# A change to a kernel

A Trainium2 kernel in Tile for eight cores. Each change is traced through the code before it is run; then its result is given, and at the end why.

## The inputs

From the reference program:

~~~python
kernel_name = 'mk_adaln_d1_jaxref_r4_8c4886'
_drawn_inputs = setup_float32
def setup_float32(seed: int=0):
    np.random.seed(seed)
    _w = jnp.asarray
    def _L0_attn_setup():
        import jax, jax.numpy as jnp
        import numpy as np
        B, S, D = (4, 512, 256)
        key = jax.random.key(0)
        k1, k2 = jax.random.split(key)
        x = jax.random.normal(k1, (B, S, D), dtype=jnp.float32)
        W = jax.random.normal(k2, (2 * D, D), dtype=jnp.float32) * 0.02
        return {'x': x, 'W': W}
    _L0_attn_in = _L0_attn_setup()
    def _L0_ffn_setup():
        import jax, jax.numpy as jnp
        import numpy as np
        H = 256
        I = 128
        E = 32
        TOP_K = 6
        N_GROUP = 8
        TOPK_GROUP = 4
        SCALE = 2.5
        N_SHARED = 2
        SI = I * N_SHARED
        B, S = (2, 256)
        key = jax.random.key(0)
        ks = jax.random.split(key, 8)
        x = jax.random.normal(ks[0], (B, S, H), jnp.float32)
        gate_weight = jax.random.normal(ks[1], (E, H), jnp.float32) * 0.02
        e_score_correction_bias = jax.random.normal(ks[2], (E,), jnp.float32) * 0.01
        experts_gate_up = jax.random.normal(ks[3], (E, 2 * I, H), jnp.float32) * 0.02
        experts_down = jax.random.normal(ks[4], (E, H, I), jnp.float32) * 0.02
        shared_gate_w = jax.random.normal(ks[5], (SI, H), jnp.float32) * 0.02
        shared_up_w = jax.random.normal(ks[6], (SI, H), jnp.float32) * 0.02
        shared_down_w = jax.random.normal(ks[7], (H, SI), jnp.float32) * 0.02
        return {'x': x, 'gate_weight': gate_weight, 'e_score_correction_bias': e_score_correction_bias, 'experts_gate_up': experts_gate_up, 'experts_down': experts_down, 'shared_gate_w': shared_gate_w, 'shared_up_w': shared_up_w, 'shared_down_w': shared_down_w}
    _L0_ffn_in = _L0_ffn_setup()
    _L0_c = _w((lambda *s: np.random.randn(*s).astype(np.float32) * 0.05)(8, 256))
    _L0_wmod = _w((lambda *s: np.random.randn(*s).astype(np.float32) * 0.05)(256, 6 * 256) * 256 ** (-0.5))
    _d = {'L0_attn_x': _L0_attn_in['x'], 'L0_attn_W': _L0_attn_in['W'], 'L0_ffn_gate_weight': _L0_ffn_in['gate_weight'], 'L0_ffn_e_score_correction_bias': _L0_ffn_in['e_score_correction_bias'], 'L0_ffn_experts_gate_up': _L0_ffn_in['experts_gate_up'], 'L0_ffn_experts_down': _L0_ffn_in['experts_down'], 'L0_ffn_shared_gate_w': _L0_ffn_in['shared_gate_w'], 'L0_ffn_shared_up_w': _L0_ffn_in['shared_up_w'], 'L0_ffn_shared_down_w': _L0_ffn_in['shared_down_w'], 'L0_c': _L0_c, 'L0_wmod': _L0_wmod}
    _x0 = _d['L0_attn_x']
    _d['L0_attn_x'] = jax.random.normal(jax.random.fold_in(jax.random.key(0), 1), (8, 512, 256), dtype=_x0.dtype)
    del _x0
    return _d
def setup_float32(seed=0):
    import zlib
    import numpy as np
    out = dict(_drawn_inputs(seed))
    spreads = {}
    factors = {'L0_ffn_gate_weight': 8.0,
     'L0_ffn_e_score_correction_bias': 8.0,
     'L0_ffn_experts_gate_up': 8.0,
     'L0_ffn_experts_down': 8.0,
     'L0_ffn_shared_gate_w': 8.0,
     'L0_ffn_shared_up_w': 8.0,
     'L0_ffn_shared_down_w': 8.0}
    for name, (base, spread) in spreads.items():
        noise = np.random.default_rng([zlib.crc32(name.encode()), seed]).standard_normal(out[name].shape)
        drawn = base * np.exp(spread * noise) if base else spread * noise
        out[name] = jnp.asarray(drawn.astype(out[name].dtype))
    for name, factor in factors.items():
        out[name] = (out[name] * factor).astype(out[name].dtype)
    return out
def setup_inputs():
    return {k: jnp.asarray(v).astype(jnp.bfloat16) for k, v in setup_float32(0).items()}
~~~

## The kernel

This version passes the check below.

~~~python
import contextlib
from concourse import mybir
import concourse.bass as bass
from concourse.masks import make_identity
ACT = mybir.ActivationFunctionType
OP = mybir.AluOpType
AX = mybir.AxisListType
bf = mybir.dt.bfloat16
f32 = mybir.dt.float32
hf = mybir.dt.float16
P = 128
D = 256
E = 32
NT = 4
EC = 8
TICK0 = 8600 % 3413
WARM = 160
POOL_UNITS = (1, 3, 5, 7, 9)
XN = hf
NUDGE = {
    190: 0.5, 207: -4, 230: -4, 235: -4, 268: -40, 282: 2, 286: 20, 293: 4, 340: 40, 344: 40, 722: 2, 734: 1, 744:
    -2, 749: -1, 754: -1, 764: 2, 774: -2, 779: -2,
}
SLACK = 350
FILLER = 1000
HOP = 200
class Ps:
    def __init__(self, pool, shape, dt, tag):
        self.args, self.tag, self.opened, self.t = (pool, shape, dt), tag, False, None
    def __call__(self):
        if self.t is None:
            pool, shape, dt = self.args
            self.t = pool.tile(shape, dt, name=self.tag, tag=self.tag)
        return self.t
class Op:
    def __init__(self, eng, dur, fn, prio, lat):
        self.eng, self.dur, self.fn, self.rank, self.prio, self.lat = eng, dur, fn, prio, prio, lat
        self.users, self.opens, self.ps = [], [], set()
class Plan:
    def __init__(self, slots):
        self.ops, self.writer, self.readers, self.slots = [], {}, {}, dict(slots)
    def op(self, eng, dur, fn, r=(), w=(), prio=0, lat=HOP):
        o = Op(eng, dur, fn, prio, lat)
        deps = set()
        for k in r:
            deps.add(self.writer[k])
            if isinstance(k, Ps):
                deps.update(x for x in self.readers.get(k, ()) if x.eng != eng)
        for k in w:
            if k in self.writer:
                deps.add(self.writer[k])
            deps.update(self.readers.get(k, ()))
        for k in r:
            self.readers.setdefault(k, []).append(o)
        for k in w:
            self.writer[k], self.readers[k] = o, []
        for k in (*r, *w):
            if isinstance(k, Ps) and k not in o.ps:
                o.ps.add(k)
                if not k.opened:
                    k.opened = True
                    o.opens.append(k)
        deps.discard(o)
        o.deps = deps
        for d in deps:
            d.users.append(o)
        o.idx = len(self.ops)
        o.prio += NUDGE.get(o.idx, 0)
        self.ops.append(o)
        return o
    def simulate(self, ops, reserved):
        ids = set(map(id, ops))
        left = {id(o): sum(id(d) in ids for d in o.deps) for o in ops}
        at = {id(o): 0 for o in ops}
        ps_left = {}
        for o in ops:
            for k in o.ps:
                ps_left[k] = ps_left.get(k, 0) + 1
        slots, free, freeing, started, log = dict(self.slots), {}, [], set(), []
        ready = [o for o in ops if not left[id(o)]]
        moe, t, cols = False, 0, {}
        def pe_rate(t):
            k = (t + TICK0) // 3413
            if cols.get(k - 1, 0) < 3060:
                return 0.833
            return 0.417 if cols.get(k - 2, 0) < 3060 else 0.513
        def duration(o):
            return o.dur * pe_rate(t) if o.eng == "PE" else o.dur
        def in_the_way(o):
            end = t + duration(o)
            for s, p in reserved.get(o.eng, ()):
                if t < s < end - SLACK and id(p) not in started and p is not o and p.prio < o.prio:
                    return s
            for p in ready:
                if p.eng == o.eng and p.prio < min(o.prio, 10) and t < at[id(p)] < end - SLACK:
                    return at[id(p)]
            return None
        while len(log) < len(ops):
            for f in [f for f in freeing if f[0] <= t]:
                freeing.remove(f)
                slots[f[1]] += 1
            nxt, best = [f[0] for f in freeing], None
            for o in sorted(ready, key=lambda o: (at[id(o)] if o.eng == "DMA" else o.prio, o.idx)):
                when = max(at[id(o)], free.get(o.eng, 0))
                if when > t:
                    nxt.append(when)
                    continue
                if any(slots[k.tag] < 1 for k in o.opens):
                    continue
                s = in_the_way(o)
                if s is not None:
                    nxt.append(s)
                    continue
                best = o
                break
            if best is None:
                t = min(x for x in nxt if x > t)
                continue
            o = best
            ready.remove(o)
            if o.rank >= FILLER and moe:
                log.append((t, None))
                for u in o.users:
                    left[id(u)] -= 1
                    if not left[id(u)]:
                        ready.append(u)
                continue
            moe = moe or 100 <= o.rank < FILLER
            started.add(id(o))
            for k in o.opens:
                slots[k.tag] -= 1
            dur = duration(o)
            if o.eng == "PE":
                k = int((t + TICK0) // 3413)
                cols[k] = cols.get(k, 0) + o.dur
            end = t + dur
            log.append((t, o))
            free[o.eng] = end
            for u in o.users:
                if id(u) not in ids:
                    continue
                at[id(u)] = max(at[id(u)], end if u.eng == o.eng == "PE" else end + o.lat)
                left[id(u)] -= 1
                if not left[id(u)]:
                    ready.append(u)
            for k in o.ps:
                ps_left[k] -= 1
                if not ps_left[k]:
                    freeing.append((end + HOP, k.tag))
        return log
    def run(self, urgent):
        need, todo = set(), [o for o in self.ops if o.rank < urgent]
        while todo:
            o = todo.pop()
            if o not in need:
                need.add(o)
                todo.extend(o.deps)
        reserved = {}
        for t, o in self.simulate([o for o in self.ops if o in need], {}):
            if o and o.rank < urgent:
                reserved.setdefault(o.eng, []).append((t, o))
        for t, o in self.simulate(self.ops, reserved):
            if o and o.fn:
                o.fn()
def input_shard_spec():
    a = ("core_a", "core_b", "hbm")
    return {"L0_attn_x": (a, None, None), "L0_c": (a, None)}
def kernel(tc, ins, outs):
    nc = tc.nc
    x = ins["L0_attn_x"][:]
    W = ins["L0_attn_W"][:]
    gw = ins["L0_ffn_gate_weight"][:]
    eb = ins["L0_ffn_e_score_correction_bias"][:]
    gu = ins["L0_ffn_experts_gate_up"][:].flatten_outer_dims()
    dn = ins["L0_ffn_experts_down"][:].flatten_outer_dims()
    sg = ins["L0_ffn_shared_gate_w"][:]
    su = ins["L0_ffn_shared_up_w"][:]
    sd = ins["L0_ffn_shared_down_w"][:]
    cvec = ins["L0_c"][:]
    wmod = ins["L0_wmod"][:]
    out = outs[0]
    EN = mybir.EngineType
    V, S, G, T = nc.vector, nc.scalar, nc.gpsimd, nc.tensor
    with (
        tc.sbuf_pool(name="cst", bufs=1) as cst,
        tc.sbuf_pool(name="wrk", bufs=2) as wrk,
        tc.psum_pool(name="ps", bufs=6) as pp,
        tc.psum_pool(name="pacc", bufs=2) as pacc,
        tc.tile_pool(name="dram", bufs=1, space=bass.MemoryType.DRAM) as dpool,
        tc.manual_schedule(engines={EN.PE, EN.Activation, EN.DVE, EN.Pool, EN.SP}),
    ):
        plan = Plan({"ps": 6, "acc": 1})
        op = plan.op
        def pst(shape, dt=f32):
            return Ps(pp, shape, dt, "ps")
        def sb(shape, dt, name):
            return cst.tile(shape, dt, name=name)
        def act_t(n, scaled=False):
            return 50 + 0.84 * n + (187 if scaled else 0)
        op("wz", 500, None, w=["wz"])
        def load(key, at, o, i, tr=False):
            if tr:
                nc.sync.dma_start_transpose(out=o, in_=i)
            else:
                nc.sync.dma_start(out=o, in_=i)
            op("load " + key, at, None, w=[key], lat=0)
        xs = [sb([P, 2, D], bf, f"xs{h}") for h in range(2)]
        ccol = sb([P, 2], bf, "ccol")
        wm = [sb([P, 2, 768], bf, f"wm{h}") for h in range(2)]
        wk = sb([P, 2, D], bf, "wk")
        wvT = sb([P, 2, D], bf, "wvT")
        gwT = sb([P, 2, E], bf, "gwT")
        eb_b = sb([P, E], bf, "eb_b")
        sgT = sb([P, 2, D], bf, "sgT")
        suT = sb([P, 2, D], bf, "suT")
        sdT = sb([P, 2, D], bf, "sdT")
        guT = [sb([P, 2, EC * 256], bf, f"guT{k}") for k in range(E // EC)]
        dnT = [sb([P, 1, EC * 256], bf, f"dnT{k}") for k in range(E // EC)]
        xr = x[0].rearrange("(h t p) d -> h p t d", p=P, h=2)
        wr = wmod.rearrange("(k p) (h n) -> h p k n", p=P, h=2)
        load("xs0", 2420, xs[0][:], xr[0])
        with nc.allow_non_contiguous_dma(reason="one vector of 256"):
            load("c", 2550, ccol[:], cvec[0].rearrange("(k p) -> p k", p=P))
        load("wm0", 3970, wm[0][:], wr[0])
        load("xs1", 4360, xs[1][:], xr[1])
        load("wk", 4760, wk[:], W[0:D, :].rearrange("(k p) n -> p k n", p=P))
        load("wvT", 5700, wvT[:], W[D : 2 * D, :], True)
        load("wm1", 6370, wm[1][:], wr[1])
        load("sgT", 7300, sgT[:], sg, True)
        load("suT", 7760, suT[:], su, True)
        load("gwT", 8500, gwT[:], gw, True)
        load("eb", 9000, eb_b[:], eb.unsqueeze(0).to_broadcast([P, E]))
        def dma(eng, dur, lat, dma_dur, done, fn, key, r=(), prio=0):
            op(eng, dur, fn, r=r, w=["issue " + key], prio=prio, lat=lat)
            op("DMA", dma_dur, None, r=["issue " + key], w=[key], prio=prio, lat=done)
        def load_tr(key, o, i, cols, prio, r=()):
            d = {512: 1154, 2048: 2072, 4096: 3864}[cols]
            dma(
                "SP", d, 1182 - d, 448 * cols / 512, 950,
                lambda: nc.sync.dma_start_transpose(out=o, in_=i), key, r, prio,
            )
        op("SP", 7400, None, w=["head"], prio=-1)
        def load_gu(k, prio):
            load_tr(f"gu{k}", guT[k][:], gu[k * EC * 256 : (k + 1) * EC * 256, :], 4096, prio, ["head"])
        def load_dn(k, prio):
            load_tr(f"dn{k}", dnT[k][:], dn[k * EC * 256 : (k + 1) * EC * 256, :], 2048, prio, ["head"])
        load_gu(0, 50)
        load_gu(1, 51)
        load_tr("sdT", sdT[:], sd, 512, 52, ["head"])
        load_gu(2, 53)
        load_gu(3, 54)
        load_dn(0, 55)
        wz = sb([P, P], bf, "wz")
        V.memset(wz[:], 0.0)
        mhalf = sb([P, 4], f32, "mhalf")
        V.memset(mhalf[:], -0.5)
        eps = sb([P, 1], f32, "eps")
        V.memset(eps[:], 1e-5)
        one = sb([P, 1], f32, "one")
        V.memset(one[:], 1.0)
        dum = sb([P, 1], f32, "dum")
        V.memset(dum[:], 0.0)
        dum2 = sb([P, 1], f32, "dum2")
        S.preload_act_table_set("natural_log_exp_and_others")
        S.activation(dum2[:], dum[:], ACT.Exp)
        identf = sb([P, P], f32, "identf")
        make_identity(nc, identf[:])
        identh = sb([P, P], hf, "identh")
        V.tensor_copy(identh[:], identf[:])
        identb = sb([P, P], bf, "identb")
        V.tensor_copy(identb[:], identf[:])
        cmask = sb([P, P], bf, "cmask")
        G.memset(cmask[:], 0.0)
        G.affine_select(
            out=cmask[:], in_=cmask[:], compare_op=OP.is_ge, fill=-1e30, base=0,
            pattern=[[-1, P]], channel_multiplier=1,
        )
        zi = sb([P, E], mybir.dt.int32, "zi")
        G.iota(zi[:], pattern=[[1, E]], base=0, channel_multiplier=0)
        zt = sb([P, E], f32, "zt")
        V.tensor_scalar(zt[:], zi[:], -1e-30, None, OP.mult)
        acc_ps = [Ps(pacc, [P, 2, D], f32, "acc")] + [Ps(pacc, [P, 1, D], f32, "acc") for _ in range(2)]
        acc_ps[0]()
        warm = acc_ps[1]()
        acc_ps[1].opened = True
        for _ in range(WARM):
            op(
                "PE", P, lambda: T.matmul(warm[:, 0, 0:P], lhsT=wz[:], rhs=wz[:], start=True, stop=True),
                r=["wz"], w=["fill"], prio=FILLER,
            )
        ce = sb([P, 2], f32, "ce")
        cr = sb([P, 2], f32, "cr")
        cs = sb([P, 2], hf, "cs")
        op("ACT", 95, lambda: S.activation(ce[:], ccol[:], ACT.Exp, scale=-1.0), r=["c"], w=["ce"])
        op("DVE", 70, lambda: V.tensor_scalar(ce[:], ce[:], 1.0, None, OP.add), r=["ce"], w=["ce"])
        op("DVE", 85, lambda: V.reciprocal(cr[:], ce[:]), r=["ce"], w=["cr"])
        op("DVE", 70, lambda: V.tensor_tensor(cs[:], cr[:], ccol[:], OP.mult), r=["cr", "c"], w=["cs"])
        mod = [sb([P, 6], f32, f"mod{h}") for h in range(2)]
        c1 = [sb([P, 2], f32, f"c1{h}") for h in range(2)]
        gp = [sb([P, 2], f32, f"gp{h}") for h in range(2)]
        gn = [sb([P, 2], f32, f"gn{h}") for h in range(2)]
        gcl = sb([P, 2], f32, "gcl")
        g16 = [sb([P, 2], hf, f"g16{h}") for h in range(2)]
        grow = [sb([P, D], f32, f"grow{h}") for h in range(2)]
        def modulation(h, prio, prio2):
            mps = pst([P, 6])
            def mm():
                for m in range(6):
                    for k in range(2):
                        T.matmul(
                            mps()[:, m : m + 1], lhsT=wm[h][:, k, m * P : (m + 1) * P], rhs=cs[:, k : k + 1],
                            start=(k == 0), stop=(k == 1),
                        )
            op("PE", 390 if h == 0 else 700, mm, r=[f"wm{h}", "cs"], w=[mps], prio=prio)
            op("ACT", 60, lambda: S.copy(mod[h][:], mps()[:]), r=[mps], w=[f"mod{h}"], prio=prio)
            op(
                "ACT", 150, lambda: S.activation(c1[h][:], mps()[:, 2:4], ACT.Identity, bias=one[:]),
                r=[mps], w=[f"c1{h}"], prio=prio,
            )
            g = mod[h][:, 4:6]
            lo, hi = f"lo{h}", f"hi{h}"
            def dve(fn, r, w):
                op("DVE", 70, fn, r=r, w=[w], prio=prio2)
            dve(lambda: V.tensor_scalar(gp[h][:], g, 0.25, None, OP.max), [f"mod{h}"], hi)
            dve(lambda: V.tensor_scalar(gn[h][:], g, -0.25, None, OP.min), [f"mod{h}"], lo)
            dve(lambda: V.scalar_tensor_tensor(gp[h][:], g, 0.0, gp[h][:], OP.is_ge, OP.mult), [hi], hi)
            dve(lambda: V.scalar_tensor_tensor(gn[h][:], g, 0.0, gn[h][:], OP.is_lt, OP.mult), [lo], lo)
            dve(lambda: V.tensor_tensor(g16[h][:], gp[h][:], gn[h][:], OP.add), [lo, hi], f"g16{h}")
            if h == 0:
                dve(lambda: V.tensor_tensor(gcl[:], gp[h][:], gn[h][:], OP.add), [lo, hi], "gcl")
            rps = pst([P, D])
            def row():
                for j in range(2):
                    T.matmul(
                        rps()[:, j * P : (j + 1) * P], lhsT=g16[h][:, j : j + 1].to_broadcast([P, P]),
                        rhs=identh[:], start=True, stop=True,
                    )
            op("PE", 256, row, r=[f"g16{h}"], w=[rps], prio=prio2)
            op("ACT", 264, lambda: S.copy(grow[h][:], rps()[:]), r=[rps], w=[f"grow{h}"], prio=prio2)
        hT = [[sb([P, 2 * P], hf, f"hT{h}{j}") for j in range(2)] for h in range(2)]
        qT = [[sb([P, 2 * P], hf, f"qT{h}{j}") for j in range(2)] for h in range(2)]
        vv = [sb([P, 2, D], hf, f"vv{h}") for h in range(2)]
        res = [sb([P, 2, D], f32, f"res{h}") for h in range(2)]
        x1 = [sb([P, D], f32, f"x1{t}") for t in range(NT)]
        h2T = [sb([P, 2, 2 * P], hf, f"h2T{h}") for h in range(2)]
        dg = sb([P, 2, P], hf, "dg")
        ebf = sb([P, E], f32, "ebf")
        def stats(src, keys, tag, prio):
            n = len(src)
            mv = sb([P, n, 2], f32, "mv" + tag)
            ve = sb([P, n], f32, "ve" + tag)
            rs = sb([P, n, 1], f32, "rs" + tag)
            for i in range(n):
                st = sb([P, 6], f32, f"st{tag}{i}")
                op("DVE", 335, lambda i=i, st=st: V.bn_stats(st[:], src[i]), r=[keys[i]], w=[f"st{tag}{i}"], prio=prio)
            for i in range(n):
                st = f"st{tag}{i}"
                op(
                    "DVE", 75, lambda i=i, st=st: V.bn_aggr(mv[:, i, :], st_tiles[st][:]),
                    r=[st], w=[f"mv{tag}{i}"], prio=prio,
                )
            if tag in ("a0", "a1", "b0"):
                op(
                    "ACT", 95, lambda: S.activation(ve[:], mv[:, :, 1], ACT.Ln, bias=eps[:]),
                    r=[f"mv{tag}{i}" for i in range(n)], w=["ve" + tag], prio=prio, lat=30,
                )
                op(
                    "ACT", 95, lambda: S.activation(rs[:, :, 0], ve[:], ACT.Exp, scale=-0.5),
                    r=["ve" + tag], w=["rs" + tag], prio=prio,
                )
            else:
                op(
                    "DVE", 70, lambda: V.tensor_scalar(ve[:], mv[:, :, 1], 1e-5, None, OP.add),
                    r=[f"mv{tag}{i}" for i in range(n)], w=["ve" + tag], prio=prio,
                )
                op(
                    "POOL", 505 if n == 1 else 664, lambda: G.tensor_tensor(rs[:, :, 0], ve[:], mhalf[:, 0:n], OP.pow),
                    r=["ve" + tag], w=["rs" + tag], prio=prio,
                )
            return mv, rs
        st_tiles = {}
        _sb = sb
        def sb(shape, dt, name):
            st_tiles[name] = _sb(shape, dt, name)
            return st_tiles[name]
        def group(h, prio):
            tiles = (2 * h, 2 * h + 1)
            kx = f"xs{h}"
            mv, rs = stats([xs[h][:, i, :] for i in range(2)], [kx, kx], f"a{h}", prio)
            hT_ps = [pst([P, 2 * P], hf) for j in range(2)]
            for i in range(2):
                xh = sb([P, D], hf, f"xh{h}{i}")
                xe, xd, X = ("DVE", 256, V)
                op(
                    xe, xd,
                    lambda i=i, xh=xh, X=X: X.tensor_scalar(
                        xh[:], xs[h][:, i, :], mv[:, i, 0:1], rs[:, i, :], OP.subtract, OP.mult
                    ),
                    r=[f"rsa{h}"], w=[f"xh{h}{i}"], prio=prio,
                )
                def tr(i=i, xh=xh):
                    for j in range(2):
                        T.transpose(hT_ps[j]()[:, i * P : (i + 1) * P], xh[:, j * P : (j + 1) * P], identh[:])
                op("PE", 256, tr, r=[f"xh{h}{i}"], w=hT_ps, prio=prio)
            op(
                "ACT", 451,
                lambda: S.activation(
                    hT[h][0][:], hT_ps[0]()[:], ACT.Identity, bias=mod[0][:, 0:1], scale=c1[0][:, 0:1]
                ),
                r=[hT_ps[0], "c10"], w=[f"hT{h}0"], prio=prio,
            )
            op(
                "DVE", 319,
                lambda: V.tensor_scalar(hT[h][1][:], hT_ps[1]()[:], c1[0][:, 1:2], mod[0][:, 1:2], OP.mult, OP.add),
                r=[hT_ps[1], "c10"], w=[f"hT{h}1"], prio=prio,
            )
            hk = [f"hT{h}0", f"hT{h}1"]
            for j in range(2):
                q = pst([P, 2 * P])
                def q_mm(j=j, q=q):
                    for k in range(2):
                        T.matmul(
                            q()[:], lhsT=wk[:, k, j * P : (j + 1) * P], rhs=hT[h][k][:], start=(k == 0), stop=(k == 1)
                        )
                op("PE", 512, q_mm, r=[*hk, "wk"], w=[q], prio=prio)
                if j == 1 or h == 1:
                    op(
                        "ACT", 264, lambda j=j, q=q: S.copy(qT[h][j][:], q()[:]), r=[q], w=[f"qT{h}{j}"], prio=prio
                    )
                else:
                    op("DVE", 331, lambda q=q: V.tensor_copy(qT[h][0][:], q()[:]), r=[q], w=[f"qT{h}0"], prio=prio)
            s_ps = []
            for t in tiles:
                nk = t + 1
                s = pst([P, nk * P])
                s_ps.append(s)
                def s_mm(t=t, nk=nk, s=s):
                    T.matmul(
                        s()[:, t * P : nk * P], lhsT=identb[:], rhs=cmask[:], start=True, stop=False,
                        skip_group_check=True,
                    )
                    for k in range(2):
                        for hh in range((nk + 1) // 2):
                            w = min(2, nk - 2 * hh) * P
                            lo = 2 * hh * P
                            T.matmul(
                                s()[:, lo : lo + w], lhsT=qT[h][k][:, (t % 2) * P : (t % 2 + 1) * P],
                                rhs=hT[hh][k][:, 0:w], start=False,
                                stop=(k == 1 and hh == (nk + 1) // 2 - 1), skip_group_check=True,
                            )
                op("PE", 128 + 256 * nk, s_mm, r=["hT00", "hT01", *hk, f"qT{h}0", f"qT{h}1"], w=[s], prio=prio)
            nm = sb([P, 2], f32, f"nm{h}")
            sm = sb([P, 2], f32, f"sm{h}")
            ri = sb([P, 2], f32, f"ri{h}")
            pT = []
            for i, t in enumerate(tiles):
                nk = t + 1
                s = s_ps[i]
                op(
                    "DVE", 65 + 1.04 * nk * P,
                    lambda i=i, s=s: V.tensor_reduce(nm[:, i : i + 1], s()[:], AX.X, OP.max, negate=True),
                    r=[s], w=[f"nm{t}"], prio=prio,
                )
                pb = sb([P, nk * P], hf, f"pb{t}")
                op(
                    "ACT", 244 + 0.84 * nk * P,
                    lambda i=i, s=s, pb=pb: S.activation(
                        pb[:], s()[:], ACT.Exp, bias=nm[:, i : i + 1], accum_out=sm[:, i : i + 1]
                    ),
                    r=[s, f"nm{t}"], w=[f"pb{t}", f"sm{t}"], prio=prio,
                )
                p_ = pst([P, nk, P], hf)
                def p_tr(nk=nk, p_=p_, pb=pb):
                    for kt in range(nk):
                        T.transpose(p_()[:, kt, :], pb[:, kt * P : (kt + 1) * P], identh[:])
                op("PE", nk * P, p_tr, r=[f"pb{t}"], w=[p_], prio=prio)
                pt = sb([P, nk, P], hf, f"pT{t}")
                pT.append(pt)
                if h == 0:
                    op(
                        "DVE", 65 + 0.52 * nk * P, lambda pt=pt, p_=p_: V.tensor_copy(pt[:], p_()[:]),
                        r=[p_], w=[f"pT{t}"], prio=prio,
                    )
                else:
                    op(
                        "ACT", act_t(nk * P), lambda pt=pt, p_=p_: S.copy(pt[:], p_()[:]),
                        r=[p_], w=[f"pT{t}"], prio=prio,
                    )
                op(
                    "DVE", 75, lambda i=i: V.reciprocal(ri[:, i : i + 1], sm[:, i : i + 1]),
                    r=[f"sm{t}"], w=[f"ri{t}"], prio=prio,
                )
            v_ps = pst([P, 2, D])
            for i in range(2):
                def v_mm(i=i):
                    for k in range(2):
                        T.matmul(
                            v_ps()[:, i, :], lhsT=hT[h][k][:, i * P : (i + 1) * P], rhs=(wvg if h else wvT)[:, k, :],
                            start=(k == 0), stop=(k == 1),
                        )
                op("PE", 512, v_mm, r=[*hk, "wvg1" if h else "wvT"], w=[v_ps], prio=prio + 1)
            if h == 0:
                op(
                    "DVE", 602,
                    lambda: V.tensor_tensor(
                        vv[h][:], v_ps()[:], grow[0][:].unsqueeze(1).to_broadcast([P, 2, D]), OP.mult
                    ),
                    r=[v_ps, "grow0"], w=[f"vv{h}"], prio=prio + 1,
                )
            else:
                op("ACT", 478, lambda: S.copy(vv[h][:], v_ps()[:]), r=[v_ps], w=[f"vv{h}"], prio=prio + 1)
            r_ps = pst([P, 2, D])
            for i in range(2):
                def r_mm(i=i):
                    T.matmul(
                        r_ps()[:, i, :], lhsT=identb[:], rhs=xs[h][:, i, :], start=(i == 0), stop=False,
                        skip_group_check=True,
                    )
                    for j in range(2):
                        T.matmul(
                            r_ps()[:, i, j * P : (j + 1) * P], lhsT=hT[h][j][:, i * P : (i + 1) * P],
                            rhs=dg[:, j, :], start=False, stop=(i == 1 and j == 1), skip_group_check=True,
                        )
                op("PE", 512, r_mm, r=[*hk, kx, "dg"], w=[r_ps], prio=prio + 2)
            for i, t in enumerate(tiles):
                op(
                    "ACT", 264, lambda i=i: S.copy(res[h][:, i, :], r_ps()[:, i, :]), r=[r_ps], w=[f"res{t}"],
                    prio=prio + 2,
                )
            for i, t in enumerate(tiles):
                a = pst([P, D])
                def pv(i=i, t=t, a=a):
                    for kt in range(t + 1):
                        T.matmul(
                            a()[:], lhsT=pT[i][:, kt, :], rhs=vv[kt // 2][:, kt % 2, :], start=(kt == 0), stop=(kt == t)
                        )
                op("PE", 256 * (t + 1), pv, r=[f"pT{t}", "vv0", f"vv{h}"], w=[a], prio=prio)
                op(
                    "DVE", 396,
                    lambda i=i, t=t, a=a: V.scalar_tensor_tensor(
                        x1[t][:], a()[:], ri[:, i : i + 1], res[h][:, i, :], OP.mult, OP.add
                    ),
                    r=[a, f"ri{t}", f"res{t}"], w=[f"x1{t}"], prio=prio,
                )
            mv2, rs2 = stats([x1[t][:] for t in tiles], [f"x1{t}" for t in tiles], f"b{h}", prio)
            t_ps = [pst([P, 2 * P], XN) for j in range(2)]
            for i, t in enumerate(tiles):
                xn = sb([P, D], XN, f"xn{t}")
                op(
                    "DVE", 323,
                    lambda i=i, t=t, xn=xn: V.tensor_scalar(
                        xn[:], x1[t][:], mv2[:, i, 0:1], rs2[:, i, :], OP.subtract, OP.mult
                    ),
                    r=[f"rsb{h}"], w=[f"xn{t}"], prio=prio,
                )
                def t2(i=i, xn=xn):
                    for j in range(2):
                        T.transpose(t_ps[j]()[:, i * P : (i + 1) * P], xn[:, j * P : (j + 1) * P],
                                    identh[:] if XN == hf else identf[:])
                op("PE", 256 if XN == hf else 512, t2, r=[f"xn{t}"], w=t_ps, prio=prio)
            op(
                "ACT", 451,
                lambda: S.activation(
                    h2T[h][:, 0, :], t_ps[0]()[:], ACT.Identity, bias=mod[1][:, 0:1], scale=c1[1][:, 0:1]
                ),
                r=[t_ps[0], "c11"], w=[f"h2T{h}0"], prio=prio,
            )
            op(
                "DVE", 319 if XN == hf else 452,
                lambda: V.tensor_scalar(
                    h2T[h][:, 1, :], t_ps[1]()[:], c1[1][:, 1:2], mod[1][:, 1:2], OP.mult, OP.add
                ),
                r=[t_ps[1], "c11"], w=[f"h2T{h}1"], prio=prio,
            )
            return sm
        cbt = [[sb([P, 8, 2 * P], bf, f"cb{h}{k}") for k in range(E // 8)] for h in range(2)]
        def gate(h, prio):
            nt = 2
            n = nt * P
            l_ps = pst([P, nt, E])
            def mm():
                for i in range(nt):
                    for k in range(2):
                        T.matmul(
                            l_ps()[:, i, :], lhsT=h2T[h][:, k, i * P : (i + 1) * P], rhs=gwT[:, k, :],
                            start=(k == 0), stop=(k == 1),
                        )
            op("PE", 512, mm, r=[f"h2T{h}0", f"h2T{h}1", "gwT", "ebf"], w=[l_ps], prio=prio)
            sc = sb([P, nt, E], f32, f"sc{h}")
            sf = sb([P, nt, E], f32, f"sf{h}")
            gs = sb([P, nt, 8], f32, f"gs{h}")
            g8 = sb([P, nt, 8], f32, f"g8{h}")
            m8 = sb([P, nt, 8], f32, f"m8{h}")
            ws = sb([P, nt], f32, f"ws{h}")
            cw = sb([P, nt, E], bf, f"cw{h}")
            sf4 = sf[:].rearrange("p t (g e) -> p t g e", e=4)
            K = f"gate{h}"
            op("ACT", 104, lambda: S.activation(sc[:], l_ps()[:], ACT.Tanh, scale=0.5), r=[l_ps, "silu"], w=[K], prio=prio)
            def dve(dur, fn):
                op("DVE", dur, fn, r=[K], w=[K], prio=prio)
            dve(102, lambda: V.tensor_scalar(sc[:], sc[:], 0.5, 0.5, OP.mult, OP.add))
            dve(135, lambda: V.tensor_tensor(sf[:], sc[:], ebf[:].unsqueeze(1).to_broadcast([P, nt, E]), OP.add))
            dve(135, lambda: V.tensor_reduce(gs[:], sf4, AX.X, OP.max))
            dve(154, lambda: [V.max(g8[:, i, :], gs[:, i, :]) for i in range(nt)])
            dve(85, lambda: V.tensor_tensor(gs[:], gs[:], g8[:, :, 3:4].to_broadcast([P, nt, 8]), OP.is_ge))
            dve(
                204,
                lambda: [
                    V.tensor_tensor(
                        sf4[:, i], sf4[:, i], gs[:, i, :].unsqueeze(2).to_broadcast([P, 8, 4]), OP.mult
                    )
                    for i in range(nt)
                ],
            )
            dve(135, lambda: V.tensor_tensor(sf[:], sf[:], zt[:].unsqueeze(1).to_broadcast([P, nt, E]), OP.add))
            dve(204, lambda: [V.max(m8[:, i, :], sf[:, i, :]) for i in range(nt)])
            dve(135, lambda: V.tensor_tensor(sf[:], sf[:], m8[:, :, 5:6].to_broadcast([P, nt, E]), OP.is_ge))
            dve(135, lambda: V.tensor_tensor(sf[:], sf[:], sc[:], OP.mult))
            dve(135, lambda: V.tensor_reduce(ws[:], sf[:], AX.X, OP.add))
            dve(70, lambda: V.tensor_scalar(ws[:], ws[:], 1e-20, 0.4, OP.add, OP.mult))
            dve(81, lambda: V.reciprocal(ws[:], ws[:]))
            dve(135, lambda: V.tensor_tensor(cw[:], sf[:], ws[:].unsqueeze(2).to_broadcast([P, nt, E]), OP.mult))
            c_ps = pst([E, n], bf)
            def c_tr():
                for i in range(nt):
                    T.transpose(c_ps()[:, i * P : (i + 1) * P], cw[:, i, :], identb[:])
            op("PE", n, c_tr, r=[K], w=[c_ps], prio=prio)
            cT = sb([E, n], bf, f"cT{h}")
            op("DVE", 198, lambda: V.tensor_copy(cT[:], c_ps()[:]), r=[c_ps], w=[f"cT{h}"], prio=prio)
            cd = dpool.tile([E, n], bf, name=f"cd{h}")
            dma(
                "POOL", 505, 270, 46, 1164, lambda: G.dma_start(out=cd[:], in_=cT[:]), f"cd{h}", [f"cT{h}"], prio
            )
            for k in range(E // 8):
                dma(
                    "SP", 379, 628, 1589, 950,
                    lambda k=k: nc.sync.dma_start(
                        out=cbt[h][k][:], in_=cd[k * 8 : (k + 1) * 8, :].unsqueeze(0).to_broadcast([P, 8, n])
                    ),
                    f"cb{h}{k}", [f"cd{h}"], (56.2 + k) if h == 0 else 60 + k,
                )
        def acc(t):
            return acc_ps[0]()[:, t, :] if t < 2 else acc_ps[t - 1]()[:, 0, :]
        def acc_key(t):
            return acc_ps[max(t - 1, 0)]
        started = set()
        left = [34] * (NT - 1) + [35]
        rg = sb([P, 2], f32, "rg")
        rg16 = sb([P, 2], hf, "rg16")
        xg = sb([P, D], hf, "xg")
        def residual_in_acc(t, prio):
            rps = pst([P, D])
            op("DVE", 75, lambda: V.reciprocal(rg[:], g16[1][:]), r=["g161", "issue cd1"], w=["rg32"], prio=prio)
            op("DVE", 75, lambda: V.tensor_copy(rg16[:], rg[:]), r=["rg32"], w=["rg"], prio=prio)
            def row():
                for j in range(2):
                    T.matmul(
                        rps()[:, j * P : (j + 1) * P], lhsT=rg16[:, j : j + 1].to_broadcast([P, P]),
                        rhs=identh[:], start=True, stop=True,
                    )
            op("PE", 256, row, r=["rg"], w=[rps], prio=prio)
            op(
                "DVE", 335, lambda: V.tensor_tensor(xg[:], x1[t][:], rps()[:], OP.mult),
                r=[rps, f"x1{t}"], w=["xg"], prio=prio,
            )
            def mm():
                left[t] -= 1
                T.matmul(
                    acc(t), lhsT=identh[:], rhs=xg[:], start=t - 1 not in started, stop=left[t] == 0,
                    skip_group_check=True,
                )
                started.add(t - 1)
            op("PE", 256, mm, r=["xg"], w=[acc_key(t)], prio=prio)
        def unit(u, t0, nt, prio):
            n = nt * P
            h, off = t0 // 2, (t0 % 2) * P
            g_ps = pst([P, 2, n])
            wkey = ["sgT", "suT"] if u < 2 else [f"gu{(u - 2) // EC}"]
            tag = f"{u}_{t0}"
            def gu_mm():
                for s in range(2):
                    for k in range(2):
                        if u < 2:
                            lhsT = (sgT, suT)[s][:, k, u * P : (u + 1) * P]
                        else:
                            c0 = ((u - 2) % EC) * 256 + s * P
                            lhsT = guT[(u - 2) // EC][:, k, c0 : c0 + P]
                        T.matmul(
                            g_ps()[:, s, :], lhsT=lhsT, rhs=h2T[h][:, k, off : off + n],
                            start=(k == 0), stop=(k == 1),
                        )
            op("PE", 4 * n, gu_mm, r=[*wkey, f"h2T{h}0", f"h2T{h}1"], w=[g_ps], prio=prio)
            tl = {}
            def silu():
                tl["sl"] = wrk.tile([P, n], bf, name=f"sl{n}", bufs=8)
                S.activation(tl["sl"][:], g_ps()[:, 0, :], ACT.Silu)
            op("ACT", 50 + 0.84 * n, silu, r=[g_ps, "silu"], w=["sl" + tag], prio=prio)
            via_pool = t0 == 0 and u in POOL_UNITS
            if via_pool:
                def up():
                    tl["up"] = wrk.tile([P, n], bf, name=f"up{n}", bufs=5)
                    S.copy(tl["up"][:], g_ps()[:, 1, :])
                op("ACT", act_t(n), up, r=[g_ps], w=["up" + tag], prio=prio)
                def pool_mult():
                    tl["ab"] = wrk.tile([P, n], bf, name=f"ab{n}", bufs=48)
                    G.tensor_tensor(tl["ab"][:], tl["sl"][:], tl["up"][:], OP.mult)
                op("POOL", 580, pool_mult, r=["up" + tag, "sl" + tag], w=["ab" + tag], prio=prio)
            def mult():
                tl["ab"] = wrk.tile([P, n], bf, name=f"ab{n}", bufs=48 if n == 256 else 24)
                V.tensor_tensor(tl["ab"][:], tl["sl"][:], g_ps()[:, 1, :], OP.mult)
            if not via_pool:
                op("DVE", 68 + 1.04 * n, mult, r=[g_ps, "sl" + tag], w=["ab" + tag], prio=prio)
            e = u - 2
            if u >= 2:
                pool = n == P and u % 2 == 0
                op(
                    "POOL" if pool else "DVE", 340 if pool else 69 + 0.52 * n,
                    lambda: (G if pool else V).tensor_tensor(
                        tl["ab"][:], tl["ab"][:], cbt[h][e // 8][:, e % 8, off : off + n], OP.mult
                    ),
                    r=["ab" + tag, f"cb{h}{e // 8}"], w=["ab" + tag], prio=prio + 2,
                )
            keys = {acc_key(t0 + i) for i in range(nt)}
            def down():
                rhs = sdT[:, u, :] if u < 2 else dnT[e // EC][:, 0, (e % EC) * 256 : (e % EC + 1) * 256]
                for i in range(nt):
                    t = t0 + i
                    bank = max(t - 1, 0)
                    left[t] -= 1
                    T.matmul(
                        acc(t), lhsT=tl["ab"][:, i * P : (i + 1) * P], rhs=rhs,
                        start=bank not in started, stop=left[t] == 0, skip_group_check=True,
                    )
                    started.add(bank)
            op(
                "PE", 256 * nt, down, r=["ab" + tag, "sdT" if u < 2 else f"dn{e // EC}"], w=list(keys), prio=prio + 4
            )
        every = {0: [sb([P, 8, 2, D], bf, "every0")], 2: [sb([P, 8, D], bf, "every2")]}
        every[3] = [sb([P, 8, D], bf, f"every3{k}") for k in range(2)]
        handle = []
        def open_exchange(shared):
            stack = contextlib.ExitStack()
            cc = stack.enter_context(
                tc.collective(
                    replica_groups=[list(range(8))], shared_outs=[e[:] for e in shared], sems=len(shared)
                )
            )
            handle[:] = [stack, cc]
        def send(k, dst, src):
            pat = "R p f -> S p R f" if len(src.shape) == 2 else "R p t d -> S p R t d"
            handle[1].remote_dma_broadcast_einops(dst, src, remote_sem=handle[1].sems[k], repeat=pat)
        def receive(k, dst):
            handle[1].wait_inc(handle[1].sems[k], 16, acquire=[dst[:]])
        def store(t, src):
            nc.sync.dma_start(out=out[:, t * P : (t + 1) * P, :].rearrange("b p d -> p b d"), in_=src)
        def finish(t0, nt, prio):
            ob = sb([P, nt, D] if nt > 1 else [P, D], bf, f"ob{t0}")
            for i in range(nt):
                t = t0 + i
                of = sb([P, D], f32, f"of{t}")
                op(
                    "DVE", 335, lambda t=t, of=of: V.tensor_tensor(of[:], acc(t), grow[1][:], OP.mult),
                    r=[acc_key(t), "grow1"], w=[f"of{t}"], prio=prio,
                )
                o = ob[:, i, :] if nt > 1 else ob[:]
                op(
                    "DVE", 335, lambda t=t, of=of, o=o: V.tensor_tensor(o, of[:], x1[t][:], OP.add),
                    r=[f"of{t}"], w=[f"ob{t}"], prio=prio,
                )
            def exchange():
                e = every[t0][0]
                open_exchange([e] if t0 == 0 else [e, *every[NT - 1]])
                send(0, e[:], ob[:])
                receive(0, e)
                if t0 == 0:
                    handle[0].close()
                for i in range(nt):
                    store(t0 + i, e[:, :, i, :] if nt > 1 else e[:])
            op("POOL", 100, exchange, r=[f"ob{t0 + i}" for i in range(nt)], w=[f"every{t0}"], prio=prio)
        def finish_last(prio):
            t = NT - 1
            half = [slice(0, P // 2), slice(P // 2, P)]
            ob = sb([P, D], bf, f"ob{t}")
            op(
                "DVE", 335, lambda: V.tensor_tensor(ob[:], acc(t), grow[1][:], OP.mult),
                r=[acc_key(t), "grow1"], w=[f"ob{t}"], prio=prio,
            )
            def exchange():
                for k, p in enumerate(half):
                    send(1 + k, every[t][k][p], ob[p])
                for k, p in enumerate(half):
                    receive(1 + k, every[t][k])
                handle[0].close()
                for k, p in enumerate(half):
                    r0 = t * P + k * (P // 2)
                    nc.sync.dma_start(
                        out=out[:, r0 : r0 + P // 2, :].rearrange("b p d -> p b d"), in_=every[t][k][p]
                    )
            op("POOL", 100, exchange, r=[f"ob{t}", "every2"], w=["end"], prio=prio)
        modulation(0, 0, 2)
        for j in range(2):
            op(
                "POOL", 620,
                lambda j=j: G.tensor_scalar(dg[:, j, :], identh[:], gcl[:, j : j + 1], None, OP.mult),
                r=["gcl"], w=["dg" if j else "dg0"], prio=3,
            )
        modulation(1, 12, 40)
        wvg = sb([P, 2, D], hf, "wvg")
        for k in range(2):
            op(
                "POOL", 640, lambda k=k: G.tensor_tensor(wvg[:, k, :], wvT[:, k, :], grow[0][:], OP.mult),
                r=["wvT", "grow0", "wvg0"][: 2 + k], w=[f"wvg{k}"], prio=11,
            )
        group(0, 0)
        sm = group(1, 10)
        op("POOL", 150, lambda: G.tensor_copy(ebf[:], eb_b[:]), r=["eb"], w=["ebf"], prio=20)
        op("ACT", 1380, lambda: S.activation(dum2[:], sm[:, 1:2], ACT.Silu), r=["sm2", "sm3"], w=["silu"], prio=5)
        gate(0, 20)
        for k in range(1, 4):
            load_tr(f"dn{k}", dnT[k][:], dn[k * EC * 256 : (k + 1) * EC * 256, :], 2048, 56.5 + k, ["cd0"])
        gate(1, 22)
        jobs = [(u, 0, 2) for u in range(34)] + [(u, 2, 2) for u in range(2, 20)]
        jobs += [(u, t, 1) for t in (2, 3) for u in (*range(20, 34), 0, 1)]
        for i, (u, t0, nt) in enumerate(jobs):
            unit(u, t0, nt, 100 + i)
            if i == 40:
                residual_in_acc(NT - 1, 100 + i)
            if i in (33, 67):
                finish(*((0, 2) if i == 33 else (2, 1)), 90)
        finish_last(90)
        plan.run(5)
~~~

## The check

Each version is built for the chip and then run in the instruction-level simulator with its race detector on. The run must end, and the outputs must be finite and agree with the reference within bounds. A version can fail by a data race, a semaphore race, a deadlock, NaN or inf, wrong values, a read of memory that it has not written, or a refusal by the build. The simulator fills memory that was never written with NaN and refuses most reads of bytes that still belong to an earlier tile. Tile gives a tile its slot at its first write; tiles of one tag take their slots in the order in which the code first writes them, while other ready work may be reordered; a deadlock over slots is found when the kernel is built.

## Change 1, to the kernel above

~~~diff
--- before.py
+++ after.py
@@ -18,8 +18,8 @@
 POOL_UNITS = (1, 3, 5, 7, 9)
 XN = hf
 NUDGE = {
-    190: 0.5, 207: -4, 230: -4, 235: -4, 268: -40, 282: 2, 286: 20, 293: 4, 340: 40, 344: 40, 722: 2, 734: 1, 744:
-    -2, 749: -1, 754: -1, 764: 2, 774: -2, 779: -2,
+    191: -40, 194: -2, 196: -4, 198: -2, 202: -40, 235: -1, 236: 20, 266: -8, 267: -12, 282: 12, 286: 0.5, 342: 8,
+    742: 1, 777: 2, 783: 2, 798: -1, 803: -2, 808: -2,
 }
 SLACK = 350
 FILLER = 1000
@@ -521,7 +521,7 @@
                             r_ps()[:, i, j * P : (j + 1) * P], lhsT=hT[h][j][:, i * P : (i + 1) * P],
                             rhs=dg[:, j, :], start=False, stop=(i == 1 and j == 1), skip_group_check=True,
                         )
-                op("PE", 512, r_mm, r=[*hk, kx, "dg"], w=[r_ps], prio=prio + 2)
+                op("PE", 512, r_mm, r=[*hk, kx, "dg0", "dg"], w=[r_ps], prio=prio + 2)
             for i, t in enumerate(tiles):
                 op(
                     "ACT", 264, lambda i=i: S.copy(res[h][:, i, :], r_ps()[:, i, :]), r=[r_ps], w=[f"res{t}"],
@@ -777,6 +777,8 @@
                 for i in range(nt):
                     store(t0 + i, e[:, :, i, :] if nt > 1 else e[:])
             op("POOL", 100, exchange, r=[f"ob{t0 + i}" for i in range(nt)], w=[f"every{t0}"], prio=prio)
+            op("DMA", 1456 * nt, None, r=[f"every{t0}"], w=[f"got{t0}"], prio=prio, lat=1350)
+            op("DMA", 1556 * nt, None, r=[f"got{t0}"], w=[f"stored{t0}"], prio=prio)
         def finish_last(prio):
             t = NT - 1
             half = [slice(0, P // 2), slice(P // 2, P)]
@@ -796,7 +798,11 @@
                     nc.sync.dma_start(
                         out=out[:, r0 : r0 + P // 2, :].rearrange("b p d -> p b d"), in_=every[t][k][p]
                     )
-            op("POOL", 100, exchange, r=[f"ob{t}", "every2"], w=["end"], prio=prio)
+            op("POOL", 100, exchange, r=[f"ob{t}", "every2"], w=["sent"], prio=prio)
+            for k in range(2):
+                op("DMA", 728, None, r=["sent"], w=[f"got{t}{k}"], prio=prio, lat=1560)
+            for k in range(2):
+                op("DMA", 780, None, r=[f"got{t}{k}"], w=[f"stored{t}{k}"], prio=prio)
         modulation(0, 0, 2)
         for j in range(2):
             op(
~~~

### Trace

1. The diff by hunk.
 - `NUDGE`: new op indices and priority offsets. It moves emission order only, and so the order in which `ps` tiles are first written.
 - `r_mm`: reads key "dg0" as well as "dg" (buffer `dg`, [P,2,P] fp16).
 - `finish`: two plan ops on model engine "DMA" with `fn=None`, keys `got{t0}` and `stored{t0}`.
 - `finish_last`: key "end" becomes "sent"; four `fn=None` ops, keys `got30`, `got31`, `stored30`, `stored31`.

2. Do the index numbers hit what they appear to hit? The count runs: `wz` 0, eleven loads 1–11, "head" 12, six `load_tr` pairs 13–24, 160 fillers 25–184, the `ce`/`cr`/`cs` ops 185–188. `modulation(0)` is 189–199: matmul 189, `mod0` copy 190, `c10` 191, four DVE ops 192–195, `g16` 196, `gcl` 197, row 198, `grow0` 199. The `dg` ops are 200 and 201. `modulation(1)` is 202–211, `wvg` 212–213, `group(0)` 214–264, `group(1)` 265–315, `ebf` 316, silu 317, `gate(0)` 318–345, `dn` loads 346–351, `gate(1)` 352–379. Units start at 380. Each nudge therefore lands on a real op. An offset changes `prio` only; `rank`, which drives `urgent`, `moe` and FILLER, keeps its value.

3. Is emission always consistent with the keys? `simulate` makes an op ready only when `left` reaches 0, and `run` calls `fn` in log order. A nudge cannot put a reader before a writer that it names. The danger is a real access with no key behind it.

4. `191: -40` puts `c10` at -40, ahead of the `mod0` copy at 0. The `hT` activation and the `V.tensor_scalar` for `hT[h][1]` read `mod[0]`, but name only "c10". Can either be emitted before 190? Both 190 and 191 become ready together when `mps` completes. After `c10` (150) ends, ACT is free, while users of `c10` wait another `lat` of 200. The copy at priority 0 lasts 60, so `in_the_way` never holds it: `end - SLACK` lies before `t`. Another ACT op could slip in only with a lower priority or a lower index, and none of the nudged negatives near there (194, 196, 198) is on ACT. The old table had 190 at +0.5, the same order. The copy is logged inside the 200 gap, so `mod0` is written first.

5. The same question for `mod1`, read under "c11". Ops 203 and 204 both have priority 12 and become ready together; the sort key `(prio, idx)` takes 203 first, and its 60 is too short to be held back. `202: -40` moves only their matmul earlier, and that still needs "wm1" and "cs". Its slot is freed after 203 and 204, neither of which needs another slot.

6. DVE in `modulation(0)`: 194 goes to 0 and 196 to -2. `gp` multiply reads and writes "hi" after the max; `g16` reads "lo" and "hi". `gcl` at 2 reads the same pair, and nothing rewrites either afterwards. Row 198 reads `g160`. No unkeyed operand appears here.

7. `dg`: op 200 writes `dg[:, 0, :]` under "dg0" and 201 writes `dg[:, 1, :]` under "dg". `r_mm` reads both halves. Formerly only "dg" was named and index order on POOL carried the first half. Naming "dg0" adds an edge to 200; `self.writer["dg0"]` exists because the ops are created before `group(0)`. The hunk can only tighten order.

8. Group nudges. 235 (`pT0` copy) -1; 236 (`ri0` reciprocal) +20, and its reader 250 names `ri0`. 266 is the second `bn_stats` and 267 the first `bn_aggr` of a1, keyed `sta10`; `rsa1` collects both `mva1` keys. 286 is the `pT2` copy; `pv` names it. 282 (`s3`) moves to priority 22.

9. Does `s3` at 22 starve in a slot cycle? "silu" needs "sm3", which needs `s3`, which opens one of six `ps` slots, while a unit's `g_ps` stays held until Silu runs. A unit matmul has priority at least 100, so when `s3` is ready it sorts first, and the reduce and Exp behind it need no slot. Units need `h2T0`, the end of all of group 0, while `s3` needs only `hT1` and `qT1`. A cycle would need at least five unit tiles opened before `qT1` exists (the sixth slot can go to `gate(0)`'s `l_ps`, which has priority 20 and is read only after "silu"), and unit matmuls rank behind every group-1 op. It is not strictly excluded by a printed line, but the priorities point against it.

10. Real `ps` slots: a tile is opened in the model only after some older tile's last user has been logged plus HOP, so that tile's users precede the new first write in program order. `sl` (8) is bounded mostly by the six `g_ps` holders, as DVE `mult` reads `g_ps`; `up` has five slots for five pool units. No nudge falls on the early units.

11. Late nudges, with finish(0) now 553–559 and the t=3 jobs from 738: 742 is the down of u=20, 777 the down of u=27, 783, 798, 803 and 808 the gate matmuls of u=29, 32, 33 and 0. Downs chain through `writer[acc_key]` in index order whatever their priority. `start` and `left` are evaluated at emission, so exactly one start per bank and the last stop remain: tile 2 has 18+16 = 34 contributions, tile 3 has 35 with the residual.

12. `342: 8`: SP issue of `cb02` goes from 58.2 to 66.2, possibly behind `cb1` loads. Its readers name `cb02`; exchange 0 depends on them, so the load precedes the store on SP.

13. New DMA ops: `fn=None`, skipped by `if o and o.fn`. They emit nothing. `got0`, `got2`, `got30`, `got31` are distinct, and no op reads "end". They only consume model time on "DMA", whose real loads carry their own semaphores from Tile. `handle` ordering: exchange 2 needs `acc_ps[2]`, which opens once `acc_ps[0]`'s readers are finished, long before 34 further downs; exchange 0 comes first and closes.

14. Weighing: one key is added to what `r_mm` reads, null ops are added, and priorities move. The riskiest access is `mod[0]` read under "c10" alone; the 200 `lat` on 191 with an idle ACT closes it. The residue is the slot order of step 9. The forecast is a pass.

Verdict before the run: it passes the check (chance of passing: 90 in 100).

### Result

The version passed the check.

## Why change 1 passed

A near version read memory that it had not written, or went out of bounds:

~~~text
concourse.bass_interp.WorkerFailure: Worker process crashed during simulation: 1 (exit code 1), 2 (exit code 1), 3 (exit code 1), 4 (exit code 1), 5 (exit code 1), 6 (exit code 1), 7 (exit code 1), 8 (exit code 1)
Worker 1 raised RuntimeError: Attempt to read data for sbuf tensor dg_208 (id: 72) accessed memory that's uninitialized
(The other workers' errors are in this exception's `raised`, and on stderr.)
~~~

From that version to this one:

~~~diff
--- before.py
+++ after.py
@@ -19,6 +19,6 @@
 XN = hf
 NUDGE = {
-    19: -4, 193: 12, 197: 40, 200: 40, 204: -2, 230: 4, 231: 8, 234: 2, 236: 12, 246: -2, 247: -40, 282: 40, 289:
-    -1, 310: 40, 338: -20, 710: 1, 738: 2, 768: 2, 778: -0.5, 783: 2, 793: -1,
+    191: -40, 194: -2, 196: -4, 198: -2, 202: -40, 235: -1, 236: 20, 266: -8, 267: -12, 282: 12, 286: 0.5, 342: 8,
+    742: 1, 777: 2, 783: 2, 798: -1, 803: -2, 808: -2,
 }
 SLACK = 350
@@ -522,5 +522,5 @@
                             rhs=dg[:, j, :], start=False, stop=(i == 1 and j == 1), skip_group_check=True,
                         )
-                op("PE", 512, r_mm, r=[*hk, kx, "dg"], w=[r_ps], prio=prio + 2)
+                op("PE", 512, r_mm, r=[*hk, kx, "dg0", "dg"], w=[r_ps], prio=prio + 2)
             for i, t in enumerate(tiles):
                 op(
~~~

The most fragile place is `r_mm`, whose `rhs=dg[:, j, :]` reads both halves of `dg`. `plan` op 200 writes half 0 under "dg0" and op 201 writes half 1 under "dg". The rule comes from the code: `run` calls `fn` in the simulated order, and, as far as data goes, `simulate` holds an op back only for keys it names.

The near version named only "dg" and had `200: 40`, putting half 0 at priority 43 and leaving half 1 at 3. Once `gcl` was ready, 201 sorted first on POOL, and the two `wvg` ops at 11 also outranked 200. With "dg" written, `r_mm` (priority 2 and, by `246: -2`, 0 in `group(0)`; 12 in `group(1)`) could be emitted with half 0 unwritten. The message names tensor `dg_208` as uninitialized; it names no instruction, but `r_mm` is the sole reader of `dg`, so it is the reader. Its key "dg" always puts op 201 before it, so the unwritten part is half 0.

The passing version drops the nudge on 200 and names "dg0", so the order no longer rests on priorities. In the kernel before the change, "dg0" was not named either; 200 and 201 both had priority 3 and the lower index went first. The near version's nudges with the "dg0" key added: not run.

On a chip. No chip run of this version is shown, and a pass in the simulator leaves that open.

The trace in hindsight. Step 7 decided it: both halves are read, index order had carried the first, and the added key can only tighten the order. Steps 2 and 11 recount correctly: `dg` at 200 and 201, `group(0)` 214–264, units from 380, the `finish(0)` ops 553–559, tile 3 from 738, 34 and 35 contributions. Two statements are literally false, without effect on the verdict. Step 6 says that no unkeyed operand appears, but ops 194 and 195 read `g`, a slice of `mod[0]`, and name only "hi" or "lo"; the max and min that write those keys name "mod0", so the order holds through them. Step 9 says that `s3` needs only `hT1` and `qT1`, but `s_mm` also names "hT00" and "hT01", which `h2T0` needs as well. Step 9 left a slot cycle around `s3` "not strictly excluded by a printed line" and rested on priorities; the build and run settle that no such deadlock arises in this version. Step 4's unkeyed `mod[0]` read, resting on simulated times, is settled for this order as well.

To carry over. When priorities in a hand-built schedule change, list each buffer that several ops write under separate keys, and check that every reader names the key of each part that it reads, itself or through an op whose key it names; equal priority and a lower index protect the unnamed one only until a nudge falls on one of the two.
